# A change to a kernel

A Trainium2 kernel in raw Bass. Each change is traced through the code before it is run; then its result is given, and at the end why.

## The inputs

From the reference program:

~~~python
kernel_name = 'mk_decoder_preln_d1_seqx_r4_022de9'
~~~

The reference program's inputs, by name, type and shape:

~~~text
x: float32 [4, 512, 1024]
ctx_4096: float32 [4, 64, 1024]
mask_SxS2_bk0: bool [512, 64]
L0_attn_ln_w: float32 [1024]
L0_attn_ln_b: float32 [1024]
L0_attn_Wq: float32 [1024, 1024]
L0_attn_Wk: float32 [256, 1024]
L0_attn_Wv: float32 [256, 1024]
L0_attn_Wo: float32 [1024, 1024]
L0_xattn_w_q: float32 [1024, 1024]
L0_xattn_w_k: float32 [256, 1024]
L0_xattn_w_v: float32 [256, 1024]
L0_xattn_w_out: float32 [1024, 1024]
L0_ffn_route_w: float32 [8, 1024]
L0_ffn_A: float32 [8, 16, 1024]
L0_ffn_Bw: float32 [8, 1024, 16]
~~~

## The kernel

This version passes the check below. Parts that the changes do not touch are left out, as marked.

~~~python
from contextlib import ExitStack
import concourse.bass as bass
from concourse import mybir
F32 = mybir.dt.float32
F16 = mybir.dt.float16
BF16 = mybir.dt.bfloat16
I32 = mybir.dt.int32
U8 = mybir.dt.uint8
ACT = mybir.ActivationFunctionType
ALU = mybir.AluOpType
AX = mybir.AxisListType
P = 128
B, S, D = 4, 512, 1024
C = 64
H, G, DH = 32, 8, 32
R = H // G
E, LR = 8, 16
NT = S // P
KC = D // P
KV = G * DH
NQKV = D + 2 * KV
NR = G + H
EPS = 1e-5
QB = 127.0
MAGIC = 1.5 * 2.0**23
SHRINK = 1.0 / 64
MASKED = -3.3895313892515355e38
RSQRT_SEED = float(0x5F3759DF)
T_USES = NT + 4 * G + NT
MX_USES = NT * H + 2 * NT
S_USES = 3 * NT + NT * H
S_RING = 3
T_RING = 1
S_COUNT = [len(range(s, S_USES, S_RING)) for s in range(S_RING)]
POOL_CHUNKS = 3
class Chain:
    def __init__(self, eng, sem, base=0):
        self.eng, self.sem, self.base, self.n = eng, sem, base, 0
    def link(self, ins):
        self.n += 1
        ins.then_inc(self.sem, 1)
        self.eng.wait_ge(self.sem, self.base + self.n)
def bc(ap, axis, n):
    a = ap.unsqueeze(axis)
    shape = list(a.shape)
    shape[axis] = n
    return a.broadcast_to(shape)
def rsqrt(eng, ch, out, v, tmp, iters=3):
    ch.link(eng.tensor_scalar(out.bitcast(I32), v.bitcast(I32), -0.5, RSQRT_SEED, ALU.mult, ALU.add))
    for _ in range(iters):
        ch.link(eng.tensor_tensor(tmp, out, out, ALU.mult))
        ch.link(eng.tensor_tensor(tmp, tmp, v, ALU.mult))
        ch.link(eng.tensor_scalar(tmp, tmp, -0.5, 1.5, ALU.mult, ALU.add))
        ch.link(eng.tensor_tensor(out, out, tmp, ALU.mult))
PIECE = 8192
PIECES_K = KV * D // 16 // PIECE
PIECES_O = D * D // 16 // PIECE
def tile_stats(eng, ch, mean_var, parts, tile, held):
    eng.bn_stats(parts[:, 0:6], tile[:, 0:S])
    ch.link(eng.bn_stats(parts[:, 6:12], tile[:, S:D]))
    eng.memset(held, 0.0)
    ch.link(eng.bn_aggr(mean_var, parts))
STEPS = NT * H
PER_G = NT * R
EARLY = PER_G + 6
STACK_AT = {2: 0, 4: 1, 6: 2}
MAX_AT = 11
SPLIT_AT = MAX_AT - 1
DVE_LINKS_A = 95
LOTS = (("keys", KV, 0), ("values", KV, D + KV), ("queries", D, KV), ("output", D, None))
def round_weights(nc, wqT, wkT, wvT, woT, wk_lanes, wo_lanes, Wt, Wo, wm, cst):
    ctx = ExitStack()
    with ctx:
        def sb(name, shape, dt):
            return ctx.enter_context(nc.sbuf_tensor("w_" + name, shape, dt))
        def sem(name):
            return ctx.enter_context(nc.semaphore("w_" + name))
        raw = [sb(f"raw_{name}", [P, KC, width], F32) for name, width, _ in LOTS]
        lanes = sb("lanes", [P, 2, 1 + PIECE], F32)
        ones = sb("ones", [P, P], F32)
        magic = sb("magic", [P, 1], F32)
        wsum = sb("wsum", [P, 4], F32)
        wr = sb("wr", [P, 4], F32)
        psW = [ctx.enter_context(nc.psum_tensor(f"psW{n}", [P, 1], F32)) for n in range(4)]
        lanes_in = [sem(f"lanes_in{i}") for i in range(2)]
        lanes_clear = sem("lanes_clear")
        piece_summed = sem("piece_summed")
        raw_in = [sem(f"raw_in{n}") for n in range(4)]
        fixed = sem("fixed")
        summed = sem("summed")
        totalled = sem("totalled")
        scaled = sem("scaled")
        rounded = sem("rounded")
        dve_links = sem("dve_links")
        block = ctx.enter_context(nc.Block())
        @block.sync
        def _(sp):
            for n, src in enumerate((wkT, wvT, wqT, woT)):
                sp.dma_start(raw[n][:], src.rearrange("(k p) n -> p k n", p=P)).then_inc(raw_in[n], 16)
        @block.gpsimd
        def _(pool):
            pool.wait_ge(lanes_clear, 1)
            for i in range(PIECES_K + PIECES_O):
                src, j = (wk_lanes, i) if i < PIECES_K else (wo_lanes, i - PIECES_K)
                if i >= 2:
                    pool.wait_ge(piece_summed, i - 1)
                pool.dma_start(lanes[0:P:8, i % 2, 1:], src[:, j * PIECE:(j + 1) * PIECE]).then_inc(lanes_in[i % 2], 16)
        @block.tensor
        def _(pe):
            pe.wait_ge(fixed, 2)
            for n in range(4):
                if n == 0:
                    pe.wait_ge(piece_summed, PIECES_K)
                elif n < 3:
                    pe.wait_ge(summed, n)
                else:
                    pe.wait_ge(piece_summed, PIECES_K + PIECES_O)
                pe.matmul(psW[n][:], ones[:], wsum[:, n:n + 1], start=True, stop=True).then_inc(totalled, 1)
        @block.scalar
        def _(act):
            for n in range(4):
                if n == 3:
                    for i in range(PIECES_K, PIECES_K + PIECES_O):
                        last = i == PIECES_K + PIECES_O - 1
                        act.wait_ge(lanes_in[i % 2], 16 * (i // 2 + 1))
                        act.wait_ge(piece_summed, i)
                        src = lanes[:, i % 2, 1 if i == PIECES_K else 0:]
                        act.activation(src, src, ACT.Abs,
                                       accum_out=wsum[:, 3:4] if last else lanes[:, (i + 1) % 2, 0:1]).then_inc(piece_summed, 1)
                act.wait_ge(scaled, n + 1)
                for k in range(KC):
                    act.activation(raw[n][:, k, :], raw[n][:, k, :], ACT.Identity, scale=wr[:, n:n + 1],
                                   bias=magic[:]).then_inc(rounded, 1)
        @block.vector
        def _(dve):
            ch = Chain(dve, dve_links)
            dve.memset(ones[:], 1.0).then_inc(fixed, 1)
            dve.memset(magic[:], MAGIC).then_inc(fixed, 1)
            dve.memset(lanes[:], 0.0).then_inc(lanes_clear, 1)
            def limit(n):
                _, width, col = LOTS[n]
                for k in range(KC):
                    w = raw[n][:, k, :]
                    dve.wait_ge(rounded, KC * n + k + 1)
                    ch.link(dve.tensor_scalar(w, w, MAGIC + 1, MAGIC - 1, ALU.min, ALU.max))
                    dve.tensor_scalar(Wo[:, k, :] if col is None else Wt[:, k, col:col + width], w, MAGIC, None,
                                      ALU.subtract)
            for n, (name, width, _) in enumerate(LOTS):
                dve.wait_ge(raw_in[n], 16)
                if n == 0:
                    dve.wait_ge(lanes_clear, 1)
                    for i in range(PIECES_K):
                        last = i == PIECES_K - 1
                        dve.wait_ge(lanes_in[i % 2], 16 * (i // 2 + 1))
                        if i > 0:
                            dve.wait_ge(piece_summed, i)
                        dve.tensor_reduce(wsum[:, 0:1] if last else lanes[:, (i + 1) % 2, 0:1],
                                          lanes[:, i % 2, 1 if i == 0 else 0:], AX.X, ALU.add,
                                          apply_absolute_value=True).then_inc(piece_summed, 1)
                elif n < 3:
                    dve.tensor_reduce(wsum[:, n:n + 1], raw[n][:].rearrange("p k n -> p (k n)"), AX.X, ALU.add,
                                      apply_absolute_value=True).then_inc(summed, 1)
                if n > 0:
                    limit(n - 1)
                dve.wait_ge(totalled, n + 1)
                ch.link(dve.tensor_scalar(wm[:, n:n + 1], psW[n][:], 1.0 / (D * width), EPS, ALU.mult, ALU.max))
                dve.reciprocal(wr[:, n:n + 1], wm[:, n:n + 1]).then_inc(scaled, 1)
            limit(3)
            ch.link(dve.tensor_scalar(cst[:, 0:1], wm[:, 0:1], wm[:, 2:3], DH**-0.5 / SHRINK**2, ALU.mult, ALU.mult))
            ch.link(dve.tensor_scalar(cst[:, 1:2], wm[:, 1:2], 1.0 / SHRINK, None, ALU.mult))
            ch.link(dve.tensor_scalar(cst[:, 2:3], cst[:, 1:2], QB, None, ALU.mult))
            ch.link(dve.tensor_scalar(cst[:, 3:4], wm[:, 3:4], 1.0 / QB, None, ALU.mult))
def phase_a(nc, x, ln_w, ln_b, cos, sin, ident, x1, Wt, Wo, cst):
    ctx = ExitStack()
    with ctx:
        def sb(name, shape, dt):
            return ctx.enter_context(nc.sbuf_tensor("a_" + name, shape, dt))
        def pb(name, shape, dt=F32):
            return ctx.enter_context(nc.psum_tensor("a_" + name, shape, dt))
        def sem(name):
            return ctx.enter_context(nc.semaphore("a_" + name))
        lnw = sb("lnw", [P, D], F32)
        lnb = sb("lnb", [P, D], F32)
        cs = sb("cs", [P, NT, DH], F32)
        sn = sb("sn", [P, NT, DH], F32)
        id32 = sb("id32", [P, P], F32)
        id16 = sb("id16", [P, P], F16)
        magic = sb("magic", [P, 1], F32)
        xt = sb("xt", [P, NT, D], F32)
        y = sb("y", [P, 2, D], F32)
        qi = sb("qi", [P, 2, D], F16)
        aT = sb("aT", [P, KC, S], F16)
        oT = sb("oT", [P, 2, KC, P], F16)
        qs = sb("qs", [P, 2, NQKV], F32)
        rot = sb("rot", [P, NR * DH], F32)
        rot2 = sb("rot2", [P, NR * DH], F32)
        heads = sb("heads", [P, NT, NR, 3 * DH], F16)
        st = sb("st", [P, 3, 1 + R, S], F16)
        Vs = sb("Vs", [P, NT, G, 2 * DH + 1], F16)
        att = sb("att", [P, NT, D], F32)
        pt = sb("pt", [P, 2, NT, S], F32)
        lo = sb("lo", [P, 2, NT, S], F16)
        bn = sb("bn", [P, NT, 12], F32)
        mv = sb("mv", [P, NT, 2], F32)
        va = sb("va", [P, NT], F32)
        held = sb("held", [P, 1 + NT], F32)
# ... lines 207 to 225 left out
        O = [bank[:, 0:NT * (DH + 1)].rearrange("p (t c) -> p t c", t=NT) for bank in psO]
# ... lines 227 to 265 left out
        def t_act(t):
            return t_place["act", t]
        def t_stack(g, n):
            return t_place["stack", g, n]
        def t_max(g):
            return t_place["max", g]
        def t_out(t):
            return t_place["out", t]
        def s_proj(t, n):
            return 3 * t + n
        def s_score(step):
            return 3 * NT + step
        @block.sync
        def _(sp):
            sp.dma_start(id32[:], ident).then_inc(ident_in, 16)
            sp.dma_start(cs[:], cos.rearrange("(t p) d -> p t d", p=P)).then_inc(consts, 16)
            sp.dma_start(sn[:], sin.rearrange("(t p) d -> p t d", p=P)).then_inc(consts, 16)
            sp.dma_start(lnw[:], ln_w.partition_broadcast(P)).then_inc(consts, 16)
            sp.dma_start(lnb[:], ln_b.partition_broadcast(P)).then_inc(consts, 16)
            with sp.Fori(0, B) as b:
                for t in range(NT):
                    sp.wait_ge(x1_out[t], 16 * b + 16)
                    sp.dma_start(xt[:, t, :], x[bass.ds(b, 1), t * P:(t + 1) * P, :].rearrange("o p n -> (o p) n")).then_inc(x_in[t], 16)
                for g in range(G):
                    sp.wait_ge(t_free, T_RING + b * T_USES + t_max(g) + 1)
                    for r in range(R):
                        sp.dma_start(st[96:98, g % 3, 1 + r, :], ms[2 * r:2 * r + 2, g % 2, :]).then_inc(max_row[g % 2], 16)
                for t in range(NT):
                    sp.wait_ge(x1_ready, b * NT + t + 1)
                    sp.dma_start(x1[bass.ds(b, 1), t * P:(t + 1) * P, :].rearrange("o p n -> (o p) n"), xt[:, t, :]).then_inc(x1_out[t], 16)
            for t in range(NT):
                sp.wait_ge(x1_out[t], 16 * B + 16)
        @block.tensor
        def _(pe):
            pe.wait_ge(ident_cast, 1)
            with pe.Fori(0, B) as b:
                def t_bank(use):
                    pe.wait_ge(t_free, b * T_USES + use + 1)
                    return psT[use % T_RING]
                def m_bank(use):
                    pe.wait_ge(m_free, b * MX_USES + use + 1)
                    return psM[use % 2]
                def s_bank(use):
                    s = use % S_RING
                    pe.wait_ge(s_free[s], b * S_COUNT[s] + use // S_RING + 1)
                    return psS[s]
                def transpose_act(t):
                    pe.wait_ge(q_int, b * NT + t + 1)
                    bank = t_bank(t_act(t))
                    for k in range(KC):
                        mm = pe.transpose(bank[:, k * P:(k + 1) * P], qi[:, t % 2, k * P:(k + 1) * P], id16[:])
                    mm.then_inc(t_full, 1)
                def project(t):
                    pe.wait_ge(t_free, b * T_USES + T_RING + t_act(t) + 1)
                    for n in range(3):
                        bank = s_bank(s_proj(t, n))
                        for k in range(KC):
                            mm = pe.matmul(bank[:], aT[:, k, t * P:(t + 1) * P], Wt[:, k, n * S:(n + 1) * S],
                                           start=(k == 0), stop=(k == KC - 1))
                        mm.then_inc(s_full[s_proj(t, n) % S_RING], 1)
                def stack(g, n):
                    if g == 0 and n == 0:
                        pe.wait_ge(heads_hi, b * 2 * NT + 2 * NT)
                        pe.wait_ge(heads_lo, b * 3 * NT + 3 * NT)
                    bank = t_bank(t_stack(g, n))
                    lot = ([g, G + R * g], [G + R * g + 1, G + R * g + 2], [G + R * g + 3])[n]
                    for i, h in enumerate(lot):
                        for t in range(NT):
                            mm = pe.transpose(bank[0:96, i * S + t * P:i * S + (t + 1) * P], heads[:, t, h, :], id16[:])
                    mm.then_inc(t_full, 1)
                def rows(w):
                    g, r, t = w // PER_G, w // NT % R, w % NT
                    pe.wait_ge(t_free, b * T_USES + T_RING + t_stack(g, (r + 1) // 2) + 1)
                    bank = m_bank(w)
                    pe.matmul(bank[:], st[0:96, g % 3, 1 + r, t * P:(t + 1) * P], st[0:96, g % 3, 0, :],
                              start=True, stop=True).then_inc(m_full, 1)
                def max_rows(g):
                    pe.wait_ge(max_ready, b * G + g + 1)
                    bank = t_bank(t_max(g))
                    for t in range(NT):
                        mm = pe.transpose(bank[0:2 * R, t * P:(t + 1) * P],
                                          nml[:, g % 2, t, :, :].rearrange("p r a -> p (r a)"), id16[:])
                    mm.then_inc(t_full, 1)
                def scores(step):
                    g, r, c = step // PER_G, step // NT % R, step % NT
                    if step % PER_G == 0:
                        pe.wait_ge(max_row[g % 2], b * 16 * R * (G // 2) + 16 * R * (g // 2 + 1))
                    use = s_score(step)
                    bank = s_bank(use)
                    pe.matmul(bank[:], st[0:98, g % 3, 0, c * P:(c + 1) * P], st[0:98, g % 3, 1 + r, :],
                              start=True, stop=True).then_inc(s_full[use % S_RING], 1)
                def weigh(h, t):
                    g = h // R
# ... lines 359 to 418 left out
                def t_take(use):
                    act.wait_ge(t_full, b * T_USES + use + 1)
                    return psT[use % T_RING]
                def s_take(use):
                    s = use % S_RING
                    act.wait_ge(s_full[s], b * S_COUNT[s] + use // S_RING + 1)
                    return psS[s], s_free[s]
                def normalise(t):
                    if t == 0:
                        act.wait_ge(ln_scale, b + 1)
                    if t >= 2:
                        act.wait_ge(q_int, b * NT + t - 1)
                    act.activation(y[:, t % 2, :], xt[:, t, :], ACT.Identity, scale=rs[:, t:t + 1],
                                   bias=va[:, t:t + 1]).then_inc(xhat, 1)
                def to_integers(t):
                    act.wait_ge(tok_scale, b * NT + t + 1)
                    act.activation(y[:, t % 2, :], y[:, t % 2, :], ACT.Identity, scale=sq[:, t:t + 1],
                                   bias=magic[:]).then_inc(q_magic, 1)
                def lay_act(t):
                    bank = t_take(t_act(t))
                    act.activation(aT[:, :, t * P:(t + 1) * P], bank[:].rearrange("p (k q) -> p k q", k=KC),
                                   ACT.Copy).then_inc(t_free, 1)
                def projected(t):
                    if t >= 2:
                        act.wait_ge(rot_cos, b * NT + t - 1)
                        act.wait_ge(heads_lo, b * 3 * NT + 3 * (t - 1))
                    for n in range(3):
                        bank, free = s_take(s_proj(t, n))
                        act.activation(qs[:, t % 2, n * S:(n + 1) * S], bank[:], ACT.Copy,
                                       scale=sx[:, t:t + 1]).then_inc(free, 1)
                def split_heads(t):
                    for n in range(3):
                        use = s_proj(t, n)
                        act.wait_ge(s_free[use % S_RING], b * S_COUNT[use % S_RING] + use // S_RING + 2)
                    act.activation(Vs[:, t, :, 0:DH], qs[:, t % 2, D + KV:NQKV].rearrange("p (g d) -> p g d", g=G),
                                   ACT.Copy).then_inc(v_hi, 1)
                    act.wait_ge(rot_done, b * NT + t + 1)
                    k_, q_ = rot[:, 0:KV].rearrange("p (h d) -> p h d", d=DH), rot[:, KV:].rearrange("p (h d) -> p h d", d=DH)
                    act.activation(heads[:, t, 0:G, 0:2 * DH].rearrange("p h (a d) -> p h a d", a=2),
                                   bc(k_, 2, 2), ACT.Copy).then_inc(heads_hi, 1)
                    act.activation(heads[:, t, G:NR, :].rearrange("p h (a d) -> p h a d", a=3)[:, :, 0:3:2, :],
                                   bc(q_, 2, 2), ACT.Copy).then_inc(heads_hi, 1)
                def lay_stack(g, n):
                    bank = t_take(t_stack(g, n))
                    first, num = ((0, 2), (2, 2), (4, 1))[n]
                    act.activation(st[0:96, g % 3, first:first + num, :].rearrange("p a q -> p (a q)"),
                                   bank[0:96, 0:num * S], ACT.Copy).then_inc(t_free, 1)
                def lay_max(g):
                    bank = t_take(t_max(g))
                    act.activation(ms[:, g % 2, :], bank[0:2 * R, 0:S], ACT.Copy).then_inc(t_free, 1)
                def exps(step):
                    h, c = divmod(step, NT)
                    if h >= 3 and c == 0:
                        act.wait_ge(pv_done, b * H + h - 2)
                    bank, free = s_take(s_score(step))
                    act.activation(pts[h % 3][:, c, :], bank[:], ACT.Exp, scale=cst[:, 0:1]).then_inc(free, 1)
# ... lines 475 to 508 left out
        @block.gpsimd
        def _(pool):
            with pool.Fori(0, B) as b:
                def scale_ln(t):
                    pool.wait_ge(xhat, b * NT + t + 1)
                    if t == 0:
                        pool.wait_ge(consts, 64)
                    pool.tensor_tensor(y[:, t % 2, :], y[:, t % 2, :], lnw[:], ALU.mult).then_inc(xw, 1)
                def rotate(t):
                    for n in range(3):
                        use = s_proj(t, n)
                        pool.wait_ge(s_free[use % S_RING], b * S_COUNT[use % S_RING] + use // S_RING + 2)
                    if t >= 1:
                        pool.wait_ge(heads_hi, b * 2 * NT + 2 * t)
                        pool.wait_ge(heads_lo, b * 3 * NT + 3 * t)
                    pool.tensor_tensor(rot[:].rearrange("p (h d) -> p h d", d=DH),
                                       qs[:, t % 2, 0:NR * DH].rearrange("p (h d) -> p h d", d=DH),
                                       bc(cs[:, t, :], 1, NR), ALU.mult).then_inc(rot_cos, 1)
                scale_ln(0)
                scale_ln(1)
                for t in range(NT):
                    if t + 2 < NT:
                        scale_ln(t + 2)
                    rotate(t)
                for h in range(H):
                    for c in range(POOL_CHUNKS):
                        use = s_score(NT * h + c)
                        pool.wait_ge(s_free[use % S_RING], b * S_COUNT[use % S_RING] + use // S_RING + 2)
                        ins = pool.tensor_tensor(los[h % 3][:, c, :], pts[h % 3][:, c, :], pt_hi[h % 3][:, c, :], ALU.subtract)
                    ins.then_inc(lo_pool, 1)
        @block.vector
        def _(dve):
# ... lines 541 to 552 left out
            with dve.Fori(0, B) as b:
                ch = Chain(dve, dve_links, b * DVE_LINKS_A)
                def m_take(use):
                    dve.wait_ge(m_full, b * MX_USES + use + 1)
                    return psM[use % 2]
                for t in range(NT):
                    dve.wait_ge(x_in[t], 16 * b + 16)
                    tile_stats(dve, ch, mv[:, t, :], bn[:, t, :], xt[:, t, :], held[:, 0:1])
                ch.link(dve.tensor_scalar(va[:], mv[:, :, 1], 1.0 + EPS, EPS * EPS, ALU.mult, ALU.add))
                rsqrt(dve, ch, rs[:], va[:], tmp[:])
                ch.link(dve.tensor_scalar(va[:], mv[:, :, 0], -1.0, None, ALU.mult))
                dve.tensor_tensor(va[:], va[:], rs[:], ALU.mult).then_inc(ln_scale, 1)
                def shift_ln(t):
                    dve.wait_ge(xw, b * NT + t + 1)
                    ch.link(dve.tensor_tensor(y[:, t % 2, :], y[:, t % 2, :], lnb[:], ALU.add))
                    ch.link(dve.tensor_reduce(am[:, t:t + 1], y[:, t % 2, :], AX.X, ALU.max, apply_absolute_value=True))
                    ch.link(dve.tensor_scalar(am[:, t:t + 1], am[:, t:t + 1], EPS, None, ALU.max))
                    ch.link(dve.tensor_scalar(sx[:, t:t + 1], am[:, t:t + 1], SHRINK / QB, None, ALU.mult))
                    ch.link(dve.reciprocal(sq[:, t:t + 1], am[:, t:t + 1]))
                    dve.tensor_scalar(sq[:, t:t + 1], sq[:, t:t + 1], QB, None, ALU.mult).then_inc(tok_scale, 1)
                def quantise(t):
                    dve.wait_ge(q_magic, b * NT + t + 1)
                    if t >= 2:
                        dve.wait_ge(t_full, b * T_USES + t_act(t - 2) + 1)
                    dve.tensor_scalar(qi[:, t % 2, :], y[:, t % 2, :], MAGIC, QB, ALU.subtract, ALU.min).then_inc(q_int, 1)
                def rotate(t):
                    for n in range(3):
                        use = s_proj(t, n)
                        dve.wait_ge(s_free[use % S_RING], b * S_COUNT[use % S_RING] + use // S_RING + 2)
                    src = qs[:, t % 2, 0:NR * DH].rearrange("p (h d) -> p h d", d=DH)
                    dst = rot2[:].rearrange("p (h d) -> p h d", d=DH)
                    hd = DH // 2
                    ch.link(dve.tensor_tensor(dst[:, :, 0:hd], src[:, :, hd:DH], bc(sn[:, t, 0:hd], 1, NR), ALU.mult))
                    ch.link(dve.tensor_tensor(dst[:, :, hd:DH], src[:, :, 0:hd], bc(sn[:, t, hd:DH], 1, NR), ALU.mult))
                    dve.wait_ge(rot_cos, b * NT + t + 1)
                    dve.tensor_tensor(rot[:], rot[:], rot2[:], ALU.add).then_inc(rot_done, 1)
                    dve.wait_ge(v_hi, b * NT + t + 1)
                    dve.tensor_tensor(Vs[:, t, :, DH + 1:], qs[:, t % 2, D + KV:NQKV].rearrange("p (g d) -> p g d", g=G),
# ... lines 591 to 598 left out
                def maxima(w):
                    g, r, t = w // PER_G, w // NT % R, w % NT
                    bank = m_take(w)
                    dve.tensor_reduce(nm[:, g % 2, t, r:r + 1], bank[:], AX.X, ALU.max, negate=True).then_inc(m_free, 1)
                def split_max(g):
                    dve.wait_ge(m_free, 2 + b * MX_USES + NT * R * (g + 1))
                    ch.link(dve.tensor_copy(nml[:, g % 2, :, :, 0], nm[:, g % 2, :, :]))
                    dve.tensor_tensor(nml[:, g % 2, :, :, 1], nm[:, g % 2, :, :], nml[:, g % 2, :, :, 0],
                                      ALU.subtract).then_inc(max_ready, 1)
                def low(h, c):
                    use = s_score(NT * h + c)
                    dve.wait_ge(s_free[use % S_RING], b * S_COUNT[use % S_RING] + use // S_RING + 2)
                    ins = dve.tensor_tensor(los[h % 3][:, c, :], pts[h % 3][:, c, :], pt_hi[h % 3][:, c, :], ALU.subtract)
                    if c == NT - 1:
                        ins.then_inc(lo_dve, 1)
                def divide(h):
                    dve.wait_ge(pv_done, b * H + h + 1)
                    ch.link(dve.reciprocal(rc[:, h % 2, :], O[h % 2][:, :, DH]))
                    dve.tensor_tensor(att[:, :, h * DH:(h + 1) * DH], O[h % 2][:, :, 0:DH], bc(rc[:, h % 2, :], 2, DH),
                                      ALU.mult).then_inc(o_free, 1)
# ... lines 619 to 630 left out
                for step in range(STEPS):
# ... lines 632 to 639 left out
                    if h >= 3 and c == 2:
                        divide(h - 3)
                for c in range(POOL_CHUNKS, NT):
                    low(H - 1, c)
                for h in range(H - 3, H):
                    divide(h)
                dve.wait_ge(o_free, 2 + (b + 1) * H)
                ch.link(dve.tensor_reduce(oam[:], att[:], AX.X, ALU.max, apply_absolute_value=True))
                ch.link(dve.tensor_scalar(oam[:], oam[:], cst[:, 1:2], EPS, ALU.mult, ALU.max))
                ch.link(dve.reciprocal(osq[:], oam[:]))
                ch.link(dve.tensor_scalar(osx[:], oam[:], cst[:, 3:4], None, ALU.mult))
                dve.tensor_scalar(osq[:], osq[:], cst[:, 2:3], None, ALU.mult).then_inc(o_scale, 1)
                for t in range(NT):
                    dve.wait_ge(o_magic, b * NT + t + 1)
                    dve.wait_ge(t_full, b * T_USES + (t_out(t - 2) if t >= 2 else t_act(NT - 2 + t)) + 1)
                    dve.tensor_scalar(qi[:, t % 2, :], y[:, t % 2, :], MAGIC, QB, ALU.subtract, ALU.min).then_inc(o_int, 1)
                for t in range(NT):
                    for n in range(2):
                        bank = m_take(NT * H + 2 * t + n)
                        half = xt[:, t, n * S:(n + 1) * S]
                        ins = dve.scalar_tensor_tensor(half, bank[:], osx[:, t:t + 1], half, ALU.mult, ALU.add)
                        ins.then_inc(m_free, 1)
                    dve.wait_ge(m_free, 2 + b * MX_USES + NT * H + 2 * t + 2)
                    dve.memset(tmp[:, t:t + 1], 0.0).then_inc(x1_ready, 1)
                assert ch.n == DVE_LINKS_A, ch.n
UP = 64.0
GP = G // 2
HC = KC // 2
NH = 2 * R
NE = E * LR
Q_USES = 2 + G + NT
W_USES = 4 * NT
X_USES = 2 * NT + GP * NT + 2 * NT + 2 * NT + NT
SPLITS = (("wq", KC * D), ("wout", KC * D), ("wk", KC * KV), ("wv", KC * KV), ("ra", KC * (NE + E)), ("bw", D))
DVE_LINKS_B = 102
def split_weights(nc, sources, parts):
    ctx = ExitStack()
    with ctx:
        raw = {n: ctx.enter_context(nc.sbuf_tensor("s_raw_" + n, [P, cols], F32)) for n, cols in SPLITS}
        raw_in = {n: ctx.enter_context(nc.semaphore("s_raw_in_" + n)) for n, _ in SPLITS}
        high = ctx.enter_context(nc.semaphore("s_high"))
        block = ctx.enter_context(nc.Block())
        @block.sync
        def _(sp):
            for n, cols in SPLITS:
                src = sources[n]
                k = src.shape[0] // P
                sp.dma_start(raw[n][:].rearrange("p (k n) -> p k n", k=k),
                             src.rearrange("(k p) n -> p k n", p=P)).then_inc(raw_in[n], 16)
        @block.scalar
        def _(act):
            for n, cols in SPLITS:
                act.wait_ge(raw_in[n], 16)
                act.activation(parts[n][0], raw[n][:], ACT.Copy, scale=UP).then_inc(high, 1)
        @block.vector
        def _(dve):
            for i, (n, cols) in enumerate(SPLITS):
                dve.wait_ge(high, i + 1)
                dve.scalar_tensor_tensor(parts[n][1], raw[n][:], UP, parts[n][0], ALU.mult, ALU.subtract)
def phase_b(nc, x1, ctxT, mask, ident, out, parts):
    ctx = ExitStack()
    with ctx:
        def sb(name, shape, dt):
            return ctx.enter_context(nc.sbuf_tensor("b_" + name, shape, dt))
        def pb(name, shape, dt=F32):
            return ctx.enter_context(nc.psum_tensor("b_" + name, shape, dt))
        def sem(name):
            return ctx.enter_context(nc.semaphore("b_" + name))
        def cols(name, k):
            return [p.rearrange("p (k n) -> p k n", k=k) for p in parts[name]]
        wq, wout, wk, wv, ra = (cols(n, KC) for n in ("wq", "wout", "wk", "wv", "ra"))
        bw = parts["bw"]
        def pair(name, shape):
            return [sb(name + "_hi", shape, F16), sb(name + "_lo", shape, F16)]
# ... lines 714 to 749 left out
        O = psV[:, 0:4 * 2 * (DH + 1)].rearrange("p (a h c) -> p a h c", a=4, h=2)
# ... lines 751 to 765 left out
        def x_ln(t, n):
            return 2 * t + n
        def x_p(u):
            return 2 * NT + u
        def x_att(t, n):
            return 2 * NT + GP * NT + 2 * t + n
        def x_ln3(t, n):
            return x_att(NT, 0) + 2 * t + n
        def x_wh(t):
            return x_ln3(NT, 0) + t
        def q_heads(g):
            return 2 + g
        def q_exp(t):
            return 2 + G + t
        def k_hi_count(b):
            return b * (4 + 2 + G)
        @block.sync
        def _(sp):
            sp.dma_start(idf[:], ident).then_inc(ident_in, 16)
            sp.dma_start(mk[:], mask.rearrange("(t p) c -> p t c", p=P)).then_inc(mask_in, 16)
            with sp.Fori(0, B) as b:
                for t in range(NT):
                    sp.wait_ge(x_out[t], 16 * b + 16)
                    sp.dma_start(xt[:, t, :], x1[bass.ds(b, 1), t * P:(t + 1) * P, :].rearrange("o p n -> (o p) n")).then_inc(x_in[t], 16)
                sp.wait_ge(ctx_lo, b + 1)
                sp.dma_start(cf[:], ctxT[bass.ds(b, 1), :, :].rearrange("o (k p) c -> p (o k) c", p=P)).then_inc(ctx_in, 16)
                for t in range(NT):
                    sp.wait_ge(out_ready, b * NT + t + 1)
                    sp.dma_start(out[bass.ds(b, 1), t * P:(t + 1) * P, :].rearrange("o p n -> (o p) n"), xt[:, t, :]).then_inc(x_out[t], 16)
            for t in range(NT):
                sp.wait_ge(x_out[t], 16 * B + 16)
        @block.tensor
        def _(pe):
            pe.wait_ge(ident_in, 16)
            pe.wait_ge(fixed, 6)
            with pe.Fori(0, B) as b:
                def x_bank(use):
                    pe.wait_ge(x_free, b * X_USES + use + 1)
                    return psX[use % 2]
                def q_bank(use):
                    pe.wait_ge(q_free, b * Q_USES + use + 1)
                    return psQ[use % 2]
                def products(bank, terms, first=True, last=True):
                    for i, (l, r) in enumerate(terms):
                        mm = pe.matmul(bank, l, r, start=(first and i == 0), stop=(last and i == len(terms) - 1))
                    return mm
                def three(l, r):
                    return [(l[0], r[0]), (l[0], r[1]), (l[1], r[0])]
                def at(pair_, *key):
                    return [p[key] for p in pair_]
                def transpose_z(t, use):
                    pe.wait_ge(z_ready, b * 2 * NT + (0 if use == x_ln else NT) + t + 1)
                    for n in range(2):
                        bank = x_bank(use(t, n))
                        for j in range(HC):
                            k = HC * n + j
                            mm = pe.transpose(bank[:, j * P:(j + 1) * P], z[:, t % 2, k * P:(k + 1) * P], idf[:])
                        mm.then_inc(x_full, 1)
# ... lines 824 to 837 left out
                def project_queries(g, half):
                    if g == 0 and half == 0:
                        pe.wait_ge(x_free, b * X_USES + 2 + 2 * NT)
                    bank = q_bank(q_heads(g)) if half == 0 else psQ[q_heads(g) % 2]
                    terms = []
                    for k in range(HC * half, HC * half + HC):
                        terms += three([p[:, k, g * P:(g + 1) * P] for p in wq], [c[:, k, :] for c in zT])
                    mm = products(bank[:], terms, first=(half == 0), last=(half == 1))
                    if half == 1:
                        mm.then_inc(q_full, 1)
                def scores(u):
                    gp, t = divmod(u, NT)
                    if t == 0:
                        pe.wait_ge(q_free, b * Q_USES + 2 + q_heads(2 * gp + 1) + 1)
                    pe.wait_ge(c_free, b * GP * NT + u + 1)
                    pe.matmul(psC[:], idb[:], bc(mb[:, t, :], 1, NH), start=True, stop=False)
                    for i in range(2):
                        g = 2 * gp + i
                        q = [p[:, g, t * P:(t + 1) * P] for p in qT]
                        mm = products(psC[:, R * i:R * i + R, :], three(q, [p[:, g] for p in kB]), first=False, last=(i == 1))
                    mm.then_inc(c_full, 1)
                def transpose_p(u):
                    pe.wait_ge(p_ready, b * GP * NT + u + 1)
                    bank = x_bank(x_p(u))
                    for j in range(4):
                        mm = pe.transpose(bank[:, j * P:(j + 1) * P],
                                          sc[:, u % 2, 2 * j:2 * j + 2, :].rearrange("p h c -> p (h c)"), idf[:])
                    mm.then_inc(x_full, 1)
                def weigh(u):
                    gp, t = divmod(u, NT)
                    pe.wait_ge(x_free, b * X_USES + 2 + x_p(u) + 1)
                    pe.wait_ge(v_free, b * GP * NT + u + 1)
                    for j in range(4):
                        g = 2 * gp + j // 2
                        mm = products(O[:, j, :, :], three([p[:, u % 2, j, :] for p in pT], [p[:, g] for p in vB]))
                    mm.then_inc(v_full, 1)
                def attend_out(t):
                    if t == 0:
                        pe.wait_ge(v_free, b * GP * NT + 1 + GP * NT)
                    for n in range(2):
                        bank = x_bank(x_att(t, n))
                        for j in range(HC):
                            k = HC * n + j
                            mm = pe.transpose(bank[:, j * P:(j + 1) * P], att[:, t, k * P:(k + 1) * P], idf[:])
                        mm.then_inc(x_full, 1)
                def w_bank(use):
                    pe.wait_ge(w_free, b * W_USES + use + 1)
                    return psW[use % 2]
                def project_out(t):
                    pe.wait_ge(x_free, b * X_USES + 2 + x_att(t, 1) + 1)
                    for n in range(2):
                        bank = w_bank(2 * t + n)
                        terms = []
                        for k in range(KC):
                            terms += three([c[:, k, t * P:(t + 1) * P] for c in oT], [p[:, k, n * S:(n + 1) * S] for p in wout])
                        products(bank[:], terms).then_inc(w_full, 1)
                def expert_rows(t):
                    pe.wait_ge(x_free, b * X_USES + 2 + x_ln3(t, 1) + 1)
                    bank = q_bank(q_exp(t))
                    terms = []
                    for k in range(KC):
                        terms += three([c[:, k, t * P:(t + 1) * P] for c in zT], [p[:, k, :] for p in ra])
                    products(bank[:, 0:NE + E], terms).then_inc(q_full, 1)
                def transpose_wh(t):
                    pe.wait_ge(wh_ready, b * NT + t + 1)
                    bank = x_bank(x_wh(t))
                    pe.transpose(bank[:, 0:P], wh[:].rearrange("p e r -> p (e r)"), idf[:]).then_inc(x_full, 1)
                def expert_out(t):
                    pe.wait_ge(x_free, b * X_USES + 2 + x_wh(t) + 1)
                    for n in range(2):
                        bank = w_bank(2 * NT + 2 * t + n)
                        products(bank[:], three([p[:, t % 2, :] for p in whT],
                                                [p[:, n * S:(n + 1) * S] for p in bw])).then_inc(w_full, 1)
# ... lines 911 to 941 left out
        def _(act):
            with act.Fori(0, B) as b:
                def high(use, dst, src_cols=None, view=None):
                    act.wait_ge(x_full, b * X_USES + use + 1)
                    bank = psX[use % 2]
                    src = bank[:] if src_cols is None else bank[:, 0:src_cols]
                    if view is not None:
                        src = src.rearrange("p (k q) -> p k q", k=view)
                    act.activation(dst, src, ACT.Copy).then_inc(x_hi, 1)
                def normalise(t, second):
                    act.wait_ge(ln_scale, 2 * b + (2 if second else 1))
                    if second or t >= 2:
                        last = (x_ln3(t - 2, 1) if t >= 2 else x_ln(t + 2, 1)) if second else x_ln(t - 2, 1)
                        act.wait_ge(x_full, b * X_USES + last + 1)
                    act.activation(z[:, t % 2, :], xt[:, t, :], ACT.Identity, scale=rs[:, t:t + 1],
                                   bias=va[:, t:t + 1]).then_inc(z_ready, 1)
                def lay_z(t, use):
                    for n in range(2):
                        high(use(t, n), zT[0][:, HC * n:HC * n + HC, t * P:(t + 1) * P], view=HC)
                def queries(g):
                    act.wait_ge(q_full, b * Q_USES + q_heads(g) + 1)
                    act.activation(qT[0][:, g, :], psQ[q_heads(g) % 2][:], ACT.Copy, scale=1.0 / UP).then_inc(q_hi, 1)
# ... lines 964 to 999 left out
                for t in range(2):
                    normalise(t, True)
                for t in range(NT):
                    lay_z(t, x_ln3)
                    if t + 2 < NT:
                        normalise(t + 2, True)
                for t in range(NT):
                    high(x_wh(t), whT[0][:, t % 2, :], src_cols=P)
        @block.vector
        def _(dve):
# ... lines 1010 to 1026 left out
            dve.wait_ge(mask_in, 16)
            dve.tensor_scalar(mb[:], mk[:], -MASKED, MASKED, ALU.mult, ALU.add).then_inc(fixed, 1)
            dve.memset(eqm[:], 0.0).then_inc(fixed, 1)
            dve.wait_ge(fixed, 6)
            links = ch.n
            with dve.Fori(0, B) as b:
                ch = Chain(dve, dve_links, links + b * DVE_LINKS_B)
                def low(use, pair_key, src_cols=None, view=None):
                    hi, lo = pair_key
                    dve.wait_ge(x_hi, b * X_USES + use + 1)
                    bank = psX[use % 2]
                    src = bank[:] if src_cols is None else bank[:, 0:src_cols]
                    if view is not None:
                        src = src.rearrange("p (k q) -> p k q", k=view)
                    dve.tensor_tensor(lo, src, hi, ALU.subtract).then_inc(x_free, 1)
                def stats(t):
                    tile_stats(dve, ch, mv[:, t, :], bn[:, t, :], xt[:, t, :], held[:, 0:1])
                def ln_factors():
                    ch.link(dve.tensor_scalar(va[:], mv[:, :, 1], EPS, None, ALU.add))
                    rsqrt(dve, ch, rs[:], va[:], tmp[:])
                    ch.link(dve.tensor_scalar(va[:], mv[:, :, 0], -1.0, None, ALU.mult))
                    dve.tensor_tensor(va[:], va[:], rs[:], ALU.mult).then_inc(ln_scale, 1)
                def low_z(t, use):
                    for n in range(2):
                        key = (slice(None), slice(HC * n, HC * n + HC), slice(t * P, (t + 1) * P))
                        low(use(t, n), (zT[0][key], zT[1][key]), view=HC)
                def low_queries(g):
                    dve.wait_ge(q_hi, k_hi_count(b) + 6 + g + 1)
                    dve.scalar_tensor_tensor(qT[1][:, g, :], psQ[q_heads(g) % 2][:], 1.0 / UP, qT[0][:, g, :],
                                             ALU.mult, ALU.subtract).then_inc(q_free, 1)
                def less_max(u):
                    dve.wait_ge(c_full, b * GP * NT + u + 1)
                    ch.link(dve.tensor_reduce(nmax[:, u % 2, :], psC[:], AX.X, ALU.max, negate=True))
                    if u >= 2:
                        dve.wait_ge(x_full, b * X_USES + x_p(u - 2) + 1)
                    dve.tensor_tensor(sc[:, u % 2], psC[:], bc(nmax[:, u % 2, :], 2, C), ALU.add).then_inc(c_free, 1)
                def divide(u):
                    gp, t = divmod(u, NT)
                    dve.wait_ge(v_full, b * GP * NT + u + 1)
                    ch.link(dve.reciprocal(rc[:], O[:, :, :, DH]))
                    dve.tensor_tensor(att[:, t, gp * NH * DH:(gp + 1) * NH * DH].rearrange("p (a h d) -> p a h d", a=4, h=2),
                                      O[:, :, :, 0:DH], bc(rc[:], 3, DH), ALU.mult).then_inc(v_free, 1)
                def add_residual(t, base, scale):
                    for n in range(2):
                        use = base + 2 * t + n
                        half = xt[:, t, n * S:(n + 1) * S]
                        dve.wait_ge(w_full, b * W_USES + use + 1)
                        dve.scalar_tensor_tensor(half, psW[use % 2][:], scale, half, ALU.mult, ALU.add).then_inc(w_free, 1)
                    dve.wait_ge(w_free, 2 + b * W_USES + base + 2 * t + 2)
                dve.wait_ge(ctx_hi, b + 1)
# ... lines 1077 to 1110 left out
                def low_att(t):
                    for n in range(2):
                        key = (slice(None), slice(HC * n, HC * n + HC), slice(t * P, (t + 1) * P))
                        low(x_att(t, n), (oT[0][key], oT[1][key]), view=HC)
# ... lines 1115 to 1145 left out
def build(nc, x, wqT, wkT, wvT, woT, wk_lanes, wo_lanes, ln_w, ln_b, cos, sin, ident, ctxT, mask, xwq, xwk, xwv, xwout, ra, bw, out):
    x1 = nc.dram_tensor("x1", (B, S, D), F32, kind="Internal").ap()
    with (
        nc.sbuf_tensor("Wt", [P, KC, NQKV], F16) as Wt,
        nc.sbuf_tensor("Wo", [P, KC, D], F16) as Wo,
        nc.sbuf_tensor("wm", [P, 4], F32) as wm,
        nc.sbuf_tensor("cst", [P, 4], F32) as cst,
# ... lines 1153 to 1156 left out
    with ctx:
        parts = {n: [ctx.enter_context(nc.sbuf_tensor(f"{n}_{p}", [P, cols], F16))[:] for p in ("hi", "lo")]
# ... lines 1159 to 1161 left out
def kernel(x, ctx_4096, mask_SxS2_bk0, L0_attn_ln_w, L0_attn_ln_b, L0_attn_Wq, L0_attn_Wk, L0_attn_Wv, L0_attn_Wo,
# ... lines 1163 to 1194 left out
    aps = {n: nc.dram_tensor(n, a.shape, mybir.dt.from_np(a.dtype), kind="ExternalInput").ap() for n, a in arrays.items()}
    out = nc.dram_tensor("out", (B, S, D), mybir.dt.float32, kind="ExternalOutput").ap()
# ... lines 1197 to 1200 left out
~~~

## The check

Each version is built for the chip and then run in the instruction-level simulator with its race detector on. The run must end, and the outputs must be finite and agree with the reference within bounds. A version can fail by a data race, a semaphore race, a deadlock, NaN or inf, wrong values, a read of memory that it has not written, or a refusal by the build. The simulator fills memory that was never written with NaN and refuses most reads of bytes that still belong to an earlier tile.

## Change 1, to the kernel above

~~~diff
--- before.py
+++ after.py
@@ -52,7 +52,7 @@
         ch.link(eng.tensor_tensor(tmp, tmp, v, ALU.mult))
         ch.link(eng.tensor_scalar(tmp, tmp, -0.5, 1.5, ALU.mult, ALU.add))
         ch.link(eng.tensor_tensor(out, out, tmp, ALU.mult))
-PIECE = 8192
+PIECE = 4096
 PIECES_K = KV * D // 16 // PIECE
 PIECES_O = D * D // 16 // PIECE
 def tile_stats(eng, ch, mean_var, parts, tile, held):
@@ -76,15 +76,18 @@
         def sem(name):
             return ctx.enter_context(nc.semaphore("w_" + name))
         raw = [sb(f"raw_{name}", [P, KC, width], F32) for name, width, _ in LOTS]
-        lanes = sb("lanes", [P, 2, 1 + PIECE], F32)
+        lanes_k = sb("lanes_k", [P, 2, 1 + PIECE], F32)
+        lanes_o = sb("lanes_o", [P, 2, 1 + PIECE], F32)
         ones = sb("ones", [P, P], F32)
         magic = sb("magic", [P, 1], F32)
         wsum = sb("wsum", [P, 4], F32)
         wr = sb("wr", [P, 4], F32)
         psW = [ctx.enter_context(nc.psum_tensor(f"psW{n}", [P, 1], F32)) for n in range(4)]
-        lanes_in = [sem(f"lanes_in{i}") for i in range(2)]
+        lanes_k_in = [sem(f"lanes_k_in{i}") for i in range(2)]
+        lanes_o_in = [sem(f"lanes_o_in{i}") for i in range(2)]
         lanes_clear = sem("lanes_clear")
-        piece_summed = sem("piece_summed")
+        summed_k = sem("summed_k")
+        summed_o = sem("summed_o")
         raw_in = [sem(f"raw_in{n}") for n in range(4)]
         fixed = sem("fixed")
         summed = sem("summed")
@@ -95,48 +98,69 @@
         block = ctx.enter_context(nc.Block())
         @block.sync
         def _(sp):
+            for i in range(2):
+                sp.wait_ge(lanes_k_in[i], 16)
             for n, src in enumerate((wkT, wvT, wqT, woT)):
                 sp.dma_start(raw[n][:], src.rearrange("(k p) n -> p k n", p=P)).then_inc(raw_in[n], 16)
         @block.gpsimd
         def _(pool):
             pool.wait_ge(lanes_clear, 1)
-            for i in range(PIECES_K + PIECES_O):
-                src, j = (wk_lanes, i) if i < PIECES_K else (wo_lanes, i - PIECES_K)
+            for i in range(PIECES_K):
                 if i >= 2:
-                    pool.wait_ge(piece_summed, i - 1)
-                pool.dma_start(lanes[0:P:8, i % 2, 1:], src[:, j * PIECE:(j + 1) * PIECE]).then_inc(lanes_in[i % 2], 16)
+                    pool.wait_ge(summed_k, i - 1)
+                pool.dma_start(lanes_k[0:P:8, i % 2, 1:], wk_lanes[:, i * PIECE:(i + 1) * PIECE]).then_inc(lanes_k_in[i % 2], 16)
         @block.tensor
         def _(pe):
             pe.wait_ge(fixed, 2)
             for n in range(4):
                 if n == 0:
-                    pe.wait_ge(piece_summed, PIECES_K)
+                    pe.wait_ge(summed_k, PIECES_K)
                 elif n < 3:
                     pe.wait_ge(summed, n)
                 else:
-                    pe.wait_ge(piece_summed, PIECES_K + PIECES_O)
+                    pe.wait_ge(summed_o, PIECES_O)
                 pe.matmul(psW[n][:], ones[:], wsum[:, n:n + 1], start=True, stop=True).then_inc(totalled, 1)
         @block.scalar
         def _(act):
-            for n in range(4):
-                if n == 3:
-                    for i in range(PIECES_K, PIECES_K + PIECES_O):
-                        last = i == PIECES_K + PIECES_O - 1
-                        act.wait_ge(lanes_in[i % 2], 16 * (i // 2 + 1))
-                        act.wait_ge(piece_summed, i)
-                        src = lanes[:, i % 2, 1 if i == PIECES_K else 0:]
-                        act.activation(src, src, ACT.Abs,
-                                       accum_out=wsum[:, 3:4] if last else lanes[:, (i + 1) % 2, 0:1]).then_inc(piece_summed, 1)
+            def load(i):
+                act.dma_start(lanes_o[0:P:8, i % 2, 1:], wo_lanes[:, i * PIECE:(i + 1) * PIECE]).then_inc(lanes_o_in[i % 2], 16)
+            def add_up(pieces):
+                for i in pieces:
+                    act.wait_ge(lanes_o_in[i % 2], 16 * (i // 2 + 1))
+                    if i > 0:
+                        act.wait_ge(summed_o, i)
+                    src = lanes_o[:, i % 2, 1 if i == 0 else 0:]
+                    act.activation(src, src, ACT.Abs, accum_out=(wsum[:, 3:4] if i == PIECES_O - 1 else
+                                                                 lanes_o[:, (i + 1) % 2, 0:1])).then_inc(summed_o, 1)
+                    if i + 2 < PIECES_O:
+                        act.wait_ge(summed_o, i + 1)
+                        load(i + 2)
+            def divide(n):
+                act.wait_ge(raw_in[n], 16)
                 act.wait_ge(scaled, n + 1)
                 for k in range(KC):
                     act.activation(raw[n][:, k, :], raw[n][:, k, :], ACT.Identity, scale=wr[:, n:n + 1],
                                    bias=magic[:]).then_inc(rounded, 1)
+            act.wait_ge(lanes_clear, 2)
+            for i in range(2):
+                act.wait_ge(lanes_k_in[i], 16)
+            for i in range(2):
+                load(i)
+            third = PIECES_O // 3
+            add_up(range(third))
+            divide(0)
+            divide(1)
+            add_up(range(third, 2 * third))
+            divide(2)
+            add_up(range(2 * third, PIECES_O))
+            divide(3)
         @block.vector
         def _(dve):
             ch = Chain(dve, dve_links)
             dve.memset(ones[:], 1.0).then_inc(fixed, 1)
             dve.memset(magic[:], MAGIC).then_inc(fixed, 1)
-            dve.memset(lanes[:], 0.0).then_inc(lanes_clear, 1)
+            dve.memset(lanes_k[:], 0.0).then_inc(lanes_clear, 1)
+            dve.memset(lanes_o[:], 0.0).then_inc(lanes_clear, 1)
             def limit(n):
                 _, width, col = LOTS[n]
                 for k in range(KC):
@@ -146,18 +170,16 @@
                     dve.tensor_scalar(Wo[:, k, :] if col is None else Wt[:, k, col:col + width], w, MAGIC, None,
                                       ALU.subtract)
             for n, (name, width, _) in enumerate(LOTS):
-                dve.wait_ge(raw_in[n], 16)
                 if n == 0:
-                    dve.wait_ge(lanes_clear, 1)
                     for i in range(PIECES_K):
-                        last = i == PIECES_K - 1
-                        dve.wait_ge(lanes_in[i % 2], 16 * (i // 2 + 1))
+                        dve.wait_ge(lanes_k_in[i % 2], 16 * (i // 2 + 1))
                         if i > 0:
-                            dve.wait_ge(piece_summed, i)
-                        dve.tensor_reduce(wsum[:, 0:1] if last else lanes[:, (i + 1) % 2, 0:1],
-                                          lanes[:, i % 2, 1 if i == 0 else 0:], AX.X, ALU.add,
-                                          apply_absolute_value=True).then_inc(piece_summed, 1)
+                            dve.wait_ge(summed_k, i)
+                        dve.tensor_reduce(wsum[:, 0:1] if i == PIECES_K - 1 else lanes_k[:, (i + 1) % 2, 0:1],
+                                          lanes_k[:, i % 2, 1 if i == 0 else 0:], AX.X, ALU.add,
+                                          apply_absolute_value=True).then_inc(summed_k, 1)
                 elif n < 3:
+                    dve.wait_ge(raw_in[n], 16)
                     dve.tensor_reduce(wsum[:, n:n + 1], raw[n][:].rearrange("p k n -> p (k n)"), AX.X, ALU.add,
                                       apply_absolute_value=True).then_inc(summed, 1)
                 if n > 0:
~~~

### Trace

1. The diff by hunk.
   - `PIECE` goes from 8192 to 4096.
   - `lanes` splits into `lanes_k` and `lanes_o`; `lanes_in` into `lanes_k_in` and `lanes_o_in`; `piece_summed` into `summed_k` and `summed_o`.
   - SP waits for the first two `lanes_k_in` before loading `raw`.
   - Pool loads only the K pieces.
   - PE waits on `summed_k` or `summed_o`.
   - ACT loads the O pieces itself (`load`), sums them (`add_up`) and scales (`divide`), interleaved, with a new wait on `raw_in[n]`.
   - DVE clears both lane buffers (`lanes_clear` reaches 2).
   - DVE loses its `lanes_clear` wait and its `raw_in` waits for n = 0 and n = 3.

2. Counts and space. `PIECES_K` = 256·1024/16/4096 = 4, and `PIECES_O` = 65536/4096 = 16. Old `lanes` took 2·8193·4 = 65544 bytes per partition. The two new buffers take 2·2·4097·4 = 65552, so growth is 8 bytes before padding. `raw` is 81920, `Wt` 24576 and `Wo` 16384; the printed total is near 189 KB, well under about 208 KiB. There are three more semaphores, 17 in this function.

3. Can Pool's `wait_ge(lanes_clear, 1)` be met by the wrong memset? `memset(lanes_k)` is issued first and `memset(lanes_o)` second, both on DVE. The Trainium skill's PSUM page states that VectorE's queue is strict FIFO and that engine-attached updates fire on completion, so the first increment is that of `lanes_k`. ACT waits for 2, covering `lanes_o`.

4. K pieces, with `lanes_k_in[0]` serving pieces 0 and 2, and `lanes_k_in[1]` serving 1 and 3.
   - Trip 0: DVE waits for 16 on slot 0, reads columns 1:, writes slot 1 column 0, and `summed_k` becomes 1.
   - Trip 1: it waits for 16 on slot 1 and `summed_k` 1, reads slot 1 from column 0, and writes slot 0 column 0.
   - Piece 2's DMA waits for `summed_k` 1, so slot 0 has been read. It writes columns 1: only, disjoint from the carry in column 0.
   - Trip 2 waits for 32 and `summed_k` 2.
   - Trip 3 waits for 32 on slot 1 and `summed_k` 3, and writes `wsum[:, 0:1]`; `summed_k` ends at 4, which PE's `wait_ge(summed_k, PIECES_K)` needs.

   Only one DMA per semaphore is in flight, because piece 2 is issued after piece 0's full 16 was consumed. The hazard of two transfers filling one count does not arise.

5. Does DVE still see the zeros in the unloaded partitions without its `lanes_clear` wait? Each DVE read waits for `lanes_k_in`, whose DMA was issued after Pool passed `lanes_clear` 1. The memset's completion therefore precedes the read through Pool and the DMA.

6. New early waits on `lanes_k_in` ≥ 16 by SP and ACT. Piece 2 on slot 0 cannot begin incrementing before piece 0 has reached 16, so the threshold 16 belongs to piece 0 alone; slot 1 behaves alike with pieces 1 and 3. These DMAs need only `lanes_clear`, so neither SP nor ACT can be part of a cycle here.

7. O pieces on ACT. `load(0)` and `load(1)` come after `lanes_clear` 2.
   - Piece 0: wait for 16 on slot 0, take Abs in place on columns 1:, carry into slot 1 column 0, `summed_o` 1. Then `wait_ge(summed_o, 1)` and `load(2)` into slot 0 columns 1:.
   - Piece 1: wait for 16 on slot 1 and `summed_o` 1, read slot 1 from column 0, carry into slot 0 column 0. `load(2)` may be in flight, but it touches columns 1: only.
   - Piece 7: wait 16·4 = 64 on slot 1 and `summed_o` 7; then `summed_o` 8 and `load(9)`.
   - Piece 13 issues `load(15)`; pieces 14 and 15 issue nothing.
   - Piece 15: wait 16·8 = 128, `accum_out` to `wsum[:, 3:4]`, `summed_o` 16.

   Can the refill overrun the activation's in-place write? The wait on `summed_o` i+1 sits before `load(i + 2)` on the issuing engine, and the increment hangs on the activation itself. That orders read and write before the DMA.

8. Is a DMA from ACT legal here? Source and destination are both F32 by the code's allocation of the lanes and the earlier copy of the same tensor, so no cast is shown. It is a plain load with 16 partitions and one 16 KiB run each. The DMA page of the Trainium skill gives plain transfers to SP and ACT through HWDGE. The stepped partition `0:P:8` is dim 0 of the pattern, and the same destination form was used from Pool. Descriptor counts are tiny.

9. `raw` reads after the moved waits. `raw[0]` and `raw[3]` are first read by ACT in `divide`, after `wait_ge(raw_in[n], 16)`. `limit(n)` reads them only after `rounded` reaches KC·n+k+1. DVE still waits on `raw_in[1]` and `raw_in[2]` before its reductions. May `divide(1)` overwrite `raw[1]` under the reduction? `divide(1)` needs `scaled` 2, which follows `totalled` 2, which follows `summed` 1 from that reduction. The order holds.

10. Deadlock over the interleaving, with `third` = 5.
    - `add_up(0..4)` needs only its own loads.
    - `divide(0)` needs `scaled` 1, from K sums and PE's first matmul; this depends on nothing later on ACT.
    - DVE at n=1 reduces, runs `limit(0)` on `rounded` 1..8, then gives `scaled` 2 for `divide(1)`.
    - ACT sums 5..9. DVE at n=2 runs `limit(1)` on `rounded` 9..16 and gives `scaled` 3.
    - `divide(2)` brings `rounded` to 24, letting `limit(2)` run at n=3.
    - ACT sums 10..15, `summed_o` becomes 16, PE issues its fourth matmul, `scaled` 4 follows, then `divide(3)` ends `rounded` at 32 for `limit(3)`.

    Every wait has an earlier producer.

11. PSUM. The fourth matmul now depends on `summed_o` 16, which follows `divide(2)` and hence `scaled` 3, so DVE's read of `psW[2]` is done. Each earlier matmul follows a DVE reduction issued after the previous bank was read and linked. No overlap appears whatever bank holds each `psW`. Each group is one matmul with `start=True`.

12. Could the smaller piece alter values? Each piece after the first begins with the carried sum in column 0, and all proceed over the same elements in the same order, so a sequential fold gives the same result. Abs of a non-negative carry leaves it unchanged. If the reduction groups terms internally, only final-bit differences in the scale arise; a rounding flip in weights near a threshold is then possible but small. The Trainium skill describes `tensor_reduce` add as folding from its first element, which supports the sequential case.

13. Weighing. No race, cycle, unwritten read or illegal operand was found, and every DMA is awaited by some engine. The riskiest new access is ACT's refill of `lanes_o` in `load(i + 2)`, closed by `act.wait_ge(summed_o, i + 1)`. The remaining doubt is the summation's last bits. The forecast is a pass.

Verdict before the run: it passes the check (chance of passing: 90 in 100).

### Result

The version passed the check.

## Why change 1 passed

A near version failed with a data race:

~~~text
RaceCondition: Single-core race (core 0)
READ(w_raw_keys) without proper synchronization with prior op WRITE(w_raw_keys) that updates w_raw_in0 to 16, but this READ only waited on w_raw_in0 >= 0. The prior op is SDMA packets on HWDGE queue of SP (qSPDynamicHW) engines 0,1,2,3,4,5,6,7,8,9,10,11,12,13,14,15 (#0 on engine 0).
Prior Instruction I-54 :  SP DMACopy wait:S[w_lanes_k_in1]>=16 out=[dt.float32@w_raw_keys_set:[[2048, 128], [256, 8], [1, 256]]] in=[dt.float32@wkT_set:[[256, 128], [32768, 8], [1, 256]]] queue=qSPDynamicHW mode=Copy oob_is_err=True cce_op=AluOpType.bypass single_packet=False ant_dge_precooked=True  update:S[w_raw_in0]+=16
[cut]
~~~

From that version to this one:

~~~diff
--- before.py
+++ after.py
@@ -137,4 +137,5 @@
                         load(i + 2)
             def divide(n):
+                act.wait_ge(raw_in[n], 16)
                 act.wait_ge(scaled, n + 1)
                 for k in range(KC):
~~~

The riskiest spot is `raw[0]` and `raw[3]`. Before the change DVE ran `dve.wait_ge(raw_in[n], 16)` for every lot before giving `scaled`, so ACT's `act.wait_ge(scaled, n + 1)` also covered the DMA. The change leaves that DVE wait only under `elif n < 3`, for lots 1 and 2. The totals of lots 0 and 3 come from `lanes_k` and `lanes_o`, so `scaled` 1 says nothing about the load of `raw[0]`, and `scaled` 4 nothing about that of `raw[3]`.

The line that keeps it right is `act.wait_ge(raw_in[n], 16)` in `divide`, the only line in which the near version differs. Its message names the SP load into `w_raw_keys`, which raises `w_raw_in0` to 16, and a READ that waited on `w_raw_in0 >= 0`. The reading instruction is cut off; it is likely the first `act.activation` of `divide(0)`. The near version has the same gap for `raw[3]`, but the printed message does not report it.

The message and the Trainium skill's DMA page point to it: on the DMA's semaphore the full 16, not an intermediate value, means that the data has landed. DVE's `limit(n)` is then covered through `rounded`.

The refill of `lanes_o` is kept right by `act.wait_ge(summed_o, i + 1)` before `load(i + 2)`.

On a chip. No chip run of this version is shown, and a pass in the simulator leaves that open.

The trace in hindsight. The forecast was right. Step 9 decided it: it found that ACT is the first reader of `raw[0]` and `raw[3]` and named `wait_ge(raw_in[n], 16)`, the very line whose absence fails in the near version. Step 13 put the `lanes_o` refill first instead; that order also holds. No step's conclusion is found false, but step 8 leans on the earlier copy of `wo_lanes`, which was issued from Pool, where a DMA may cast; that copy does not show that the dtypes agree, and the pass bears it out. The recounts agree: 4 and 16 pieces, 17 semaphores, 65552 lane bytes, final slot counts of 32 and 128. Step 12 cites only `tensor_reduce`, which does not cover ACT's `accum_out` sum of lot 3; the pass settles that the values stay within the check's bounds.

To carry over. When a sum is taken from a separate copy of the data and the summing engine's wait on the original's DMA semaphore is dropped, find each original's new first reader and check that its engine waits for that DMA's full count, directly or through another engine.
